# A change to a kernel

A Trainium2 kernel in raw Bass. Each change is traced through the code before it is run; then its result is given, and at the end why.

## The inputs

From the reference program:

~~~python
kernel_name = 'mk_gnn_preln_d2_gnn_r64_27f813'
~~~

The reference program's inputs, by name, type and shape:

~~~text
x: float32 [256, 1024]
src: int32 [8448]
dst: int32 [8448]
edge_weight: float32 [8448]
L0_gnn_W_hh: float32 [2048, 1024]
L0_gnn_b_hh: float32 [1024]
L0_gnn_W_oo: float32 [2048, 1024]
L0_gnn_b_oo: float32 [1024]
L0_gnn_W_ho: float32 [2048, 1024]
L0_gnn_b_ho: float32 [1024]
L0_gnn_W_a: float32 [1024, 1]
L0_gnn_b_a: float32 [1]
L0_gnn_W_hn: float32 [2048, 1024]
L0_gnn_b_hn: float32 [1024]
L0_gnn_W_on: float32 [2048, 1024]
L0_gnn_b_on: float32 [1024]
L1_gnn_bias: float32 [1024]
~~~

## The kernel

This version passes the check below. Parts that the changes do not touch are left out, as marked.

~~~python
import concourse.bass as bass
from concourse import mybir
from contextlib import ExitStack
P = 128
N = 256
NT = N // P
D = 1024
KC = D // P
HALF = 512
E = 8448
ET = E // P
NH = 64
GT = 6
OO_TILES = 5
HO0 = 1 + OO_TILES
HO_TILES = ET - HO0
PAIRS = HO_TILES // (2 * GT)
UNITS = 10
WSLOTS = 4
STEP = WSLOTS
RING = 3
NEG = -3.0e38
EPS = 1e-5
CAST = 1056
def gnn_block(nc, x, edge_ids, dst_row, edge_w, weights, bias_rows, b_oo, w_a, b_a, l1_bias, out):
    f32, f32r, bf16, i32 = mybir.dt.float32, mybir.dt.float32r, mybir.dt.bfloat16, mybir.dt.int32
    ALU = mybir.AluOpType
    ACT = mybir.ActivationFunctionType
    AX = mybir.AxisListType
    h_rows = nc.dram_tensor("h_rows", (N, D), f32, kind="Internal").ap()
    p_ho = nc.dram_tensor("p_ho", (N, D), f32, kind="Internal").ap()
    q_ho = nc.dram_tensor("q_ho", (N, D), f32, kind="Internal").ap()
    p_oo = nc.dram_tensor("p_oo", (N, D), f32, kind="Internal").ap()
    q_oo = nc.dram_tensor("q_oo", (N, D), f32, kind="Internal").ap()
    by_tile = lambda t: t.rearrange("(a p) d -> p a d", p=P)
    ctx = ExitStack()
    with ctx:
        sb = lambda name, shape, dt: ctx.enter_context(nc.sbuf_tensor(name, shape, dt))
        pb = lambda name, shape, dt: ctx.enter_context(nc.psum_tensor(name, shape, dt))
        sem = lambda name: ctx.enter_context(nc.semaphore(name))
        def shared(*makes):
            with ExitStack() as part:
                return [part.enter_context(nc.sbuf_tensor(*m)) for m in makes]
        _, hsh, hsl = shared(("t_low", [P, 2, NT, D], f32), ("hsh", [P, 2, KC, P], f32r),
                             ("hsl", [P, 2, KC, P], f32r))
        T = sb("T", [P, 4, NT, D], f32)
        AT, Wd, h2, h2T = shared(("AT", [P, NT, N], f32), ("Wd", [P, NT, N], f32), ("h2", [P, NT, N], f32),
                                 ("h2T", [P, NT, N], f32))
        W = sb("W", [P, WSLOTS, D], f32)
        Wh = sb("Wh", [P, WSLOTS, D], f32r)
        Wl = sb("Wl", [P, WSLOTS, D], f32r)
        xs = sb("xs", [P, NT, D], f32)
        h = sb("h", [P, NT, D], f32)
        hTh = sb("hTh", [P, KC, N], f32r)
        hTl = sb("hTl", [P, KC, N], f32r)
        G = sb("G", [P, GT, D], f32)
        wa = sb("wa", [P, D], f32)
        brep = sb("brep", [P, D], f32)
        brow = sb("brow", [4, D], f32)
        sel = sb("sel", [4, 4, P], f32)
        ids = sb("ids", [P, ET, 2], i32)
        idf = sb("idf", [P, ET, 2], f32)
        ew = sb("ew", [P, ET], f32)
        ewh = sb("ewh", [P, ET], f32r)
        ewl = sb("ewl", [P, ET], f32r)
        stage_p = sb("stage_p", [P, 2 * GT], i32)
        stage_q = sb("stage_q", [P, 2 * GT], i32)
        stage_h = sb("stage_h", [P, 2], i32)
        dstb = sb("dstb", [P, E], bf16)
        eqT = sb("eqT", [P, 2, NT, GT * P], bf16)
        negm = sb("negm", [P, NT, GT * P], bf16)
        masked = sb("masked", [P, NT, GT * P], bf16)
        ident = sb("ident", [P, P], f32)
        iota = sb("iota", [P, N], f32)
        pid = sb("pid", [P, NT], f32)
        zero = sb("zero", [P, HALF], bf16)
        bar = sb("bar", [P, 1], f32)
        st = sb("st", [P, NT, 2, 6], f32)
# ... lines 79 to 81 left out
        nb = sb("nb", [P, NT], f32)
# ... lines 83 to 91 left out
        exh = sb("exh", [P, GT], f32r)
        exl = sb("exl", [P, GT], f32r)
        ohd = sb("ohd", [P, RING, N], f32r)
        ohs = sb("ohs", [P, RING, N], bf16)
        R = sb("R", [P, RING, 4, N], f32r)
        A = sb("A", [P, NT, N], f32)
        den = sb("den", [P, NT], f32)
        psG = pb("psG", [P, 4, HALF], f32)
        psB = pb("psB", [P, 2, HALF], f32)
        psA = pb("psA", [P, NT, N], f32)
        psW = pb("psW", [P, NT, N], f32)
        psM = psB[:, 0, GT // 2 * P:GT // 2 * P + 3 * GT]
        rowsB = psB[:, :, 0:GT // 2 * P]
        s_x, s_ids, s_ew, s_wa, s_small, s_dstb = map(sem, ("x_in", "ids_in", "ew_in", "wa_in", "small_in", "dstb_in"))
        s_w = [sem(f"w_in{i}") for i in range(WSLOTS)]
        s_hi, s_lo, s_wused = sem("w_high_made"), sem("w_low_made"), sem("w_used")
        s_hTl, s_hsTl = sem("hT_low"), sem("hsT_low")
        s_ohs, s_prod = sem("src_onehot"), sem("src_products")
        s_lb = sem("l1_bias_in")
        s_const, s_pool = sem("const_made"), sem("pool_step")
        s_hst, s_hg = sem("h_stored"), [sem("hsrc_in"), sem("hdst_in")]
        s_tab = [sem("p_ho_stored"), sem("q_ho_stored"), sem("p_oo_stored"), sem("q_oo_stored")]
        s_gp = [sem(f"p_rows{i}") for i in range(GT)]
        s_gq = [sem(f"q_rows{i}") for i in range(GT)]
        s_claim = sem("slot_claimed")
        s_used = sem("rows_used")
        s_v, s_a, s_t = sem("vector_step"), sem("scalar_step"), sem("tensor_step")
        s_h, s_hT, s_hTc = sem("h_made"), sem("hT_made"), sem("hT_copied")
# ... lines 120 to 125 left out
        s_oh, s_ohu = sem("onehot_ready"), sem("onehot_used")
# ... lines 127 to 129 left out
        s_Wd, s_st2, s_sd2, s_nb2, s_h2 = sem("Wd_copied"), sem("var2"), sem("std2"), sem("norm2"), sem("h2_made")
        s_h2T, s_h2Tc, s_y, s_o, s_out = sem("h2T_made"), sem("h2T_copied"), sem("y_made"), sem("out_ready"), sem("out_stored")
        s_var, s_sd, s_nb = sem("var1"), sem("std1"), sem("norm1")
# ... lines 133 to 136 left out
        def _(sp):
            for t in range(NT):
                sp.dma_start(xs[:, t, :], by_tile(x)[:, t, :]).then_inc(s_x, 16)
            sp.dma_start(ids[:, :, :], edge_ids).then_inc(s_ids, 16)
            def load(v, s):
                row = (v * WSLOTS + s) * P
                sp.dma_start(W[:, s, :], weights[bass.ds(row, P), :]).then_inc(s_w[s], 16)
            for s in range(WSLOTS):
                load(0, s)
            sp.dma_start(ew[:, :], edge_w).then_inc(s_ew, 16)
            sp.dma_start(brow[:, :], bias_rows).then_inc(s_small, 16)
            sp.dma_start(bar[:, :], b_a.broadcast_to((P, 1))).then_inc(s_small, 16)
            for s in range(WSLOTS):
                sp.wait_ge(s_lo, s + 1)
                load(1, s)
            sp.dma_start(wa[:, :], w_a.broadcast_to((P, D))).then_inc(s_wa, 16)
            sp.dma_start(brep[:, :], b_oo.broadcast_to((P, D))).then_inc(s_wa, 16)
            with sp.Fori(2, UNITS * KC // WSLOTS) as v:
                for s in range(WSLOTS):
                    sp.wait_ge(s_lo, v * WSLOTS + s + 1 - WSLOTS)
                    load(v, s)
            sp.wait_ge(s_boo, NT)
            sp.dma_start(brep[:, :], l1_bias.broadcast_to((P, D))).then_inc(s_lb, 16)
            for t in range(NT):
                sp.wait_ge(s_o, t + 1)
                sp.dma_start(by_tile(out)[:, t, :], xs[:, t, :]).then_inc(s_out, 16)
            sp.wait_ge(s_out, 16 * NT)
        @block.gpsimd
        def _(pool):
            nc.gpsimd.memset(ident[:, :], 0.0).then_inc(s_pool, 1)
            nc.gpsimd.memset(sel[:, :, :], 0.0).then_inc(s_pool, 1)
            nc.gpsimd.memset(zero[:, :], 0.0)
            nc.gpsimd.memset(epst[:, :], EPS)
# ... lines 170 to 183 left out
            nc.gpsimd.tensor_copy(stage_q[:, :], ids[:, HO0:HO0 + 2 * GT, 1])
            nc.gpsimd.tensor_copy(idf[:, :, :], ids[:, :, :]).then_inc(s_pool, 1)
            pool.wait_ge(s_pool, 3)
            pool.wait_ge(s_hst, 16)
            for c in range(2):
                nc.gpsimd.indirect_dma_start(out=G[:, c, :], out_offset=None, in_=h_rows,
                                             in_offset=bass.IndirectOffsetOnAxis(ap=stage_h[:, c:c + 1], axis=0)
                                             ).then_inc(s_hg[c], 16)
            for c in range(E // CAST):
                pool.dma_start(dstb[:, c * CAST:(c + 1) * CAST],
                               dst_row[:, c * CAST:(c + 1) * CAST].broadcast_to((P, CAST))).then_inc(s_dstb, 16)
            def p_rows(n, slot, table, j):
                nc.gpsimd.indirect_dma_start(out=G[:, slot, :], out_offset=None, in_=table,
                                             in_offset=bass.IndirectOffsetOnAxis(ap=stage_p[:, j:j + 1], axis=0)
                                             ).then_inc(s_gp[slot], 16)
            def q_rows(lap, slot, table, j):
                pool.wait_ge(s_gp[slot], 16 * (lap + 1))
                pool.sem_inc(s_claim, 1)
                nc.gpsimd.indirect_dma_start(out=G[:, slot, :], out_offset=None, in_=table,
                                             in_offset=bass.IndirectOffsetOnAxis(ap=stage_q[:, j:j + 1], axis=0),
                                             compute_op=ALU.add).then_inc(s_gq[slot], 16)
            LAG = 3
            def stage(dst_tile, i, col, count, tile0):
                nc.gpsimd.tensor_copy(dst_tile[:, 0:count], ids[:, bass.ds(tile0, count), col])
            def pair(i, first, last):
                n0 = 2 * GT * i
                for j in range(2 * GT):
                    slot = j % GT
                    if not (first and j < GT):
                        pool.wait_ge(s_used, n0 + j + 1 - GT)
                        pool.sem_inc(s_claim, 1)
                    if first and j == 0:
                        pool.wait_ge(s_tab[0], 16)
                        pool.wait_ge(s_hsT, 4)
                    p_rows(n0 + j, slot, p_ho, j)
                    if j == LAG - 1 and not first:
                        for k in range(GT):
                            pool.wait_ge(s_gq[k], 16 * 2 * i)
                        pool.sem_inc(s_claim, 1)
                        nc.gpsimd.tensor_copy(stage_q[:, :], ids[:, bass.ds(HO0 + n0, 2 * GT), 1]
                                              ).then_inc(s_pool, 1)
                        pool.wait_ge(s_pool, 3 + 2 * i)
                        pool.sem_inc(s_claim, 1)
                    if j >= LAG:
                        if first and j == LAG:
                            pool.wait_ge(s_tab[1], 16)
                        k = j - LAG
                        q_rows(2 * i + k // GT, k % GT, q_ho, k)
                for k in range(2 * GT - LAG, 2 * GT):
                    q_rows(2 * i + k // GT, k % GT, q_ho, k)
                if not last:
                    nc.gpsimd.tensor_copy(stage_p[:, :], ids[:, bass.ds(HO0 + n0 + 2 * GT, 2 * GT), 0]
                                          ).then_inc(s_pool, 1)
                    pool.wait_ge(s_pool, 4 + 2 * i)
                    pool.sem_inc(s_claim, 1)
            pair(0, True, False)
            with pool.Fori(1, PAIRS - 1) as i:
                pair(i, False, False)
            pair(PAIRS - 1, False, True)
            nc.gpsimd.tensor_copy(stage_p[:, 0:OO_TILES], ids[:, 1:HO0, 0]).then_inc(s_pool, 1)
            for k in range(GT):
                pool.wait_ge(s_gq[k], 16 * 2 * PAIRS)
            nc.gpsimd.tensor_copy(stage_q[:, 0:OO_TILES], ids[:, 1:HO0, 1]).then_inc(s_pool, 1)
            pool.wait_ge(s_pool, 3 + 2 * (PAIRS - 1) + 2)
            pool.wait_ge(s_tab[2], 16)
            pool.wait_ge(s_tab[3], 16)
            for j in range(OO_TILES):
                pool.wait_ge(s_used, HO_TILES + j + 1 - GT)
                p_rows(HO_TILES + j, j, p_oo, j)
            for j in range(OO_TILES):
                q_rows(2 * PAIRS, j, q_oo, j)
        @block.scalar
        def _(act):
            steps = [0]
            def done(ins):
                steps[0] += 1
                ins.then_inc(s_a, 1)
                act.wait_ge(s_a, steps[0])
# ... lines 262 to 270 left out
            def high(q, slot, lap, first=False):
                act.wait_ge(s_w[slot], 16 * (lap + 1))
                if not first:
                    act.wait_ge(s_wused, q - WSLOTS + 1)
                nc.scalar.copy(Wh[:, slot, :], W[:, slot, :]).then_inc(s_hi, 1)
            def highs(q0, q1):
                for q in range(q0, q1):
                    high(q, q % WSLOTS, q // WSLOTS, first=q < WSLOTS)
            def evac(u, banks):
                act.wait_ge(s_wused, KC * (u + 1))
                for dst, src in banks:
                    nc.scalar.copy(dst, src).then_inc(s_evac, 1)
            def banks_to(tile):
                return [(tile[:, b // 2, b % 2 * HALF:(b % 2 + 1) * HALF], psG[:, b, :]) for b in range(4)]
# ... lines 285 to 302 left out
            act.wait_ge(s_evac, 8)
            act.dma_start(by_tile(q_ho), T[:, 1, :, :]).then_inc(s_tab[1], 16)
            highs(2 * KC + 3, 4 * KC)
            def exps(g):
                act.wait_ge(s_ed, g + 1)
                nc.scalar.activation(ex[:, :], ed[:, :], ACT.Exp).then_inc(s_ex, 1)
            def products(g, tile0):
                for k in range(GT):
                    act.wait_ge(s_ohs, g * GT + k + 1)
                    col = bass.ds(tile0 + k, 1)
                    for q, val in ((1, exl[:, k:k + 1]), (2, ewh[:, col]), (3, ewl[:, col])):
                        last = nc.scalar.activation(R[:, k % RING, q, :], ohs[:, k % RING, :], ACT.Copy,
                                                    scale=val.bitcast(f32))
                    last.then_inc(s_prod, 1)
            def step(g, q0, tile0):
                for s in range(STEP):
                    high(q0 + s, s, g + 2 * STEP)
                exps(g)
                products(g, tile0)
            step(0, 4 * KC, HO0)
            step(1, 4 * KC + STEP, HO0 + GT)
            act.wait_ge(s_tab[0], 16)
            act.wait_ge(s_tab[1], 16)
            evac(4, banks_to(T[:, 0, :, :]))
            with act.Fori(1, PAIRS - 1) as j:
                for r in range(2):
                    step(2 * j + r, (2 * j + r) * STEP + 4 * KC, HO0 + (2 * j + r) * GT)
                act.wait_ge(s_wused, KC * (j + 5))
                for b in range(4):
                    nc.scalar.copy(T[:, bass.ds(j, 1), b // 2, b % 2 * HALF:(b % 2 + 1) * HALF].rearrange("p a d -> p (a d)"),
                                   psG[:, b, :]).then_inc(s_evac, 1)
            act.dma_start(by_tile(p_oo), T[:, 0, :, :]).then_inc(s_tab[2], 16)
            act.wait_ge(s_boo, NT)
            act.dma_start(by_tile(q_oo), T[:, 1, :, :]).then_inc(s_tab[3], 16)
            g = 2 * PAIRS - 2
            highs(8 * KC, 8 * KC + 6)
            exps(g)
            highs(8 * KC + 6, 9 * KC)
            products(g, HO0 + g * GT)
            act.wait_ge(s_hst, 16)
            evac(8, [(h[0:NH, 0, b * HALF:(b + 1) * HALF], psG[0:NH, b, :]) for b in range(2)])
            highs(9 * KC, 9 * KC + 6)
            exps(g + 1)
            highs(9 * KC + 6, 10 * KC)
            products(g + 1, HO0 + (g + 1) * GT)
            evac(9, [(h[NH:P, 0, b * HALF:(b + 1) * HALF], psG[NH:P, b, :]) for b in range(2)]
                 + banks_to(h)[2:])
            exps(g + 2)
            products(g + 2, 0)
            for j in range(NT):
                act.wait_ge(s_AT, j + 1)
                nc.scalar.copy(AT[:, j, :], psB[:, j, 0:N]).then_inc(s_ATc, 1)
            act.wait_ge(s_ohu, GT * (2 * PAIRS + 1))
            nc.scalar.copy(Wd[:, :, :], psW[:, :, :]).then_inc(s_Wd, 1)
            for t in range(NT):
                act.wait_ge(s_st2, t + 1)
                nc.scalar.activation(sd[:, t:t + 1], mv[:, t, 1:2], ACT.Sqrt, bias=epst[:, 0:1]).then_inc(s_sd2, 1)
                act.wait_ge(s_nb2, t + 1)
                nc.scalar.activation(h2[:, t, :], xs[:, t, 0:N], ACT.Relu, bias=nb[:, t:t + 1],
                                     scale=rs[:, t:t + 1]).then_inc(s_h2, 1)
            for t in range(NT):
                act.wait_ge(s_h2T, t + 1)
# ... lines 365 to 367 left out
        def _(dve):
            steps = [0]
            def chain(ins):
                steps[0] += 1
                ins.then_inc(s_v, 1)
                dve.wait_ge(s_v, steps[0])
            def norm(t, var_sem, sd_sem, nb_sem, count):
                for b in range(2):
                    chain(nc.vector.bn_stats(st[:, t, b, :], xs[:, t, b * HALF:(b + 1) * HALF]))
                nc.vector.bn_aggr(mv[:, t, :], st[:, t, :, :].rearrange("p b s -> p (b s)")).then_inc(var_sem, 1)
            for t in range(NT):
                dve.wait_ge(s_x, 16 * NT)
                norm(t, s_var, None, None, 0)
            dve.wait_ge(s_sd, 1)
            chain(nc.vector.reciprocal(rs[:, :], sd[:, :]))
            nc.vector.scalar_tensor_tensor(out=nb[:, :], in0=mv[:, :, 0], scalar=-1.0, in1=rs[:, :],
                                           op0=ALU.mult, op1=ALU.mult).then_inc(s_nb, 1)
            def low(q, slot):
                dve.wait_ge(s_hi, q + 1)
                nc.vector.tensor_tensor(Wl[:, slot, :], W[:, slot, :], Wh[:, slot, :].bitcast(f32), ALU.subtract
                                        ).then_inc(s_lo, 1)
            def lows(q0, q1):
                for q in range(q0, q1):
                    low(q, q % WSLOTS)
# ... lines 392 to 408 left out
            dve.wait_ge(s_pool, 3)
            dve.wait_ge(s_dstb, E // CAST * 16)
            CH = 13
            def rows(g, par, k0, k1, hh=False):
                for k in range(k0, k1):
                    slot = k
                    dve.wait_ge(s_gq[slot], 16 * (g + 1))
                    nc.vector.scalar_tensor_tensor(out=G[:, slot, :], in0=G[:, slot, :], scalar=0.0, in1=wa[:, :],
                                                   op0=ALU.max, op1=ALU.mult, accum_out=lg[:, par, k:k + 1]
                                                   ).then_inc(s_used, 1)
            def logits(g, par, n_used):
                dve.wait_ge(s_used, n_used)
                nc.vector.tensor_scalar(lg[:, par, :], lg[:, par, :], bar[:, 0:1], None, ALU.add).then_inc(s_lg, 1)
            def post1(g, par, base, tile0):
                for c in range(NT):
                    dve_in = dstb[:, bass.ds(tile0 * P, GT * P)]
                    nc.vector.tensor_scalar(eqT[:, par, c, :], dve_in, pid[:, c:c + 1], None, ALU.is_equal
                                            ).then_inc(s_ind, 1)
                    nc.vector.tensor_scalar(negm[:, c, :], dve_in, pid[:, c:c + 1], NEG, ALU.not_equal, ALU.mult
                                            ).then_inc(s_v, 1)
                dve.wait_ge(s_v, base + 2)
                dve.wait_ge(s_bc, g + 1)
                dve.sem_inc(s_rowsok, 1)
                for c in range(NT):
                    nc.vector.tensor_tensor_reduce(
                        out=masked[:, c, :].rearrange("p (a e) -> p a e", a=2), in0=rowsB,
                        in1=negm[:, c, :].rearrange("p (a e) -> p a e", a=2), scale=1.0,
                        scalar=mx[:, 1 - par, c:c + 1], op0=ALU.add, op1=ALU.max,
                        accum_out=mx[:, par, c:c + 1]).then_inc(s_v, 1)
                dve.wait_ge(s_v, base + 4)
                nc.vector.tensor_tensor(ed[:, GT:GT + NT], mx[:, 1 - par, :], mx[:, par, :], ALU.subtract
                                        ).then_inc(s_v, 1)
                nc.vector.tensor_copy(msp[:, :, 0], mx[:, par, :]).then_inc(s_v, 1)
                dve.wait_ge(s_v, base + 6)
                nc.vector.tensor_tensor(mres[:, 0, :], mx[:, par, :], msp[:, :, 0], ALU.subtract).then_inc(s_v, 1)
                dve.wait_ge(s_v, base + 7)
                nc.vector.tensor_copy(msp[:, :, 1], mres[:, 0, :]).then_inc(s_v, 1)
                dve.wait_ge(s_v, base + 8)
                nc.vector.tensor_tensor(mres[:, 1, :], mres[:, 0, :], msp[:, :, 1], ALU.subtract).then_inc(s_v, 1)
                dve.wait_ge(s_v, base + 9)
                nc.vector.tensor_copy(msp[:, :, 2], mres[:, 1, :]).then_inc(s_m, 1)
            def post2(g, par, base):
                dve.wait_ge(s_mg, g + 1)
                nc.vector.tensor_reduce(mg[:, :], psM.rearrange("p (t s) -> p t s", s=3), AX.X, ALU.add
                                        ).then_inc(s_v, 1)
                dve.wait_ge(s_v, base + 10)
                nc.vector.tensor_tensor(ed[:, 0:GT], lg[:, par, :], mg[:, :], ALU.subtract).then_inc(s_ed, 1)
                dve.wait_ge(s_ex, g + 1)
                nc.vector.tensor_copy(exh[:, :], ex[:, 0:GT]).then_inc(s_v, 1)
                dve.wait_ge(s_v, base + 11)
                nc.vector.tensor_tensor(exl[:, :], ex[:, 0:GT], exh[:, :].bitcast(f32), ALU.subtract
                                        ).then_inc(s_v, 1)
                dve.wait_ge(s_v, base + 12)
            def post3(g, tile0, first):
                for k in range(GT):
                    r = k % RING
                    if not (first and k < RING):
                        dve.wait_ge(s_ohu, g * GT + k + 1 - RING)
                    col = bass.ds(tile0 + k, 1)
                    srcs = idf[:, col, 0]
                    nc.vector.tensor_scalar(ohs[:, r, :], iota[:, :], srcs, None, ALU.is_equal).then_inc(s_ohs, 1)
                    nc.vector.tensor_scalar(ohd[:, r, :], iota[:, :], idf[:, col, 1], None, ALU.is_equal)
                    nc.vector.tensor_scalar(R[:, r, 0, :], iota[:, :], srcs, exh[:, k:k + 1].bitcast(f32),
                                            ALU.is_equal, ALU.mult).then_inc(s_oh, 1)
            def post4(g, base):
                dve.wait_ge(s_ohu, GT * (g + 1))
                for c in range(NT):
                    last = nc.vector.scalar_tensor_tensor(out=A[:, c, :], in0=A[:, c, :],
                                                          scalar=ex[:, GT + c:GT + c + 1], in1=psA[:, c, :],
                                                          op0=ALU.mult, op1=ALU.add)
                last.then_inc(s_acc, 1)
            base0 = steps[0]
            def vbase(g):
                return base0 + g * (CH - 1)
            def step(g, par, first=False, chunks=STEP, tail=False):
                q0 = 4 * KC + g * STEP
                tile0 = HO0 + g * GT
                for k in range(2):
                    if chunks:
                        low(q0 + k, k)
                    rows(g + 1, 1 - par, k, k + 1)
                if not first:
                    dve.wait_ge(s_acc, g)
                post1(g, par, vbase(g), tile0)
                low(q0 + 2, 2)
                rows(g + 1, 1 - par, 2, 4)
                post2(g, par, vbase(g))
                low(q0 + 3, 3)
                rows(g + 1, 1 - par, 4, 5)
                post3(g, tile0, first)
                rows(g + 1, 1 - par, 5, 6)
                logits(g + 1, 1 - par, (g + 2) * GT)
                post4(g, 0)
            for k in range(GT):
                lows(2 * KC + 3 * k - (1 if k == GT - 1 else 0) * 0, min(2 * KC + 3 * k + 3, 4 * KC))
                rows(0, 0, k, k + 1)
            logits(0, 0, GT)
            dve.wait_ge(s_wused, KC * 4)
            nc.vector.scalar_tensor_tensor(out=psG[:, 0:2, :].rearrange("p b d -> p (b d)"),
                                           in0=psG[:, 0:2, :].rearrange("p b d -> p (b d)"), scalar=0.0,
                                           in1=wa[:, :], op0=ALU.max, op1=ALU.mult,
                                           accum_out=lg0[:, 0:1]).then_inc(s_hh, 1)
            step(0, 0, first=True)
            step(1, 1)
            with dve.Fori(1, PAIRS - 1) as j:
                step(2 * j, 0)
                step(2 * j + 1, 1)
            dve.wait_ge(s_evac, 8 + 4 * 2)
            for t in range(NT):
                nc.vector.tensor_tensor(T[:, 1, t, :], T[:, 1, t, :], brep[:, :], ALU.add).then_inc(s_boo, 1)
            g = 2 * PAIRS - 2
            tile0 = HO0 + g * GT
            lows(8 * KC, 8 * KC + 2)
            rows(g + 1, 1, 0, 1)
            lows(8 * KC + 2, 8 * KC + 4)
            rows(g + 1, 1, 1, 2)
            dve.wait_ge(s_acc, g)
            post1(g, 0, vbase(g), tile0)
            lows(8 * KC + 4, 8 * KC + 6)
            rows(g + 1, 1, 2, 4)
            post2(g, 0, vbase(g))
            lows(8 * KC + 6, 9 * KC)
            rows(g + 1, 1, 4, 5)
            post3(g, tile0, False)
            rows(g + 1, 1, 5, 6)
            logits(g + 1, 1, (g + 2) * GT)
            post4(g, 0)
            g = 2 * PAIRS - 1
            tile0 = HO0 + g * GT
            def oo_rows(j0, j1):
                for j in range(j0, j1):
                    dve.wait_ge(s_gq[j], 16 * (2 * PAIRS + 1))
                    nc.vector.scalar_tensor_tensor(out=G[:, j, :], in0=G[:, j, :], scalar=0.0, in1=wa[:, :],
                                                   op0=ALU.max, op1=ALU.mult, accum_out=lg[:, 0, j + 1:j + 2]
                                                   ).then_inc(s_used, 1)
            nc.vector.tensor_copy(lg[:, 0, 0:1], lg0[:, :]).then_inc(s_used, 1)
            lows(9 * KC, 9 * KC + 2)
            oo_rows(0, 1)
# ... lines 547 to 559 left out
            dve.wait_ge(s_acc, g)
            post1(g, 0, vbase(g), 0)
            post2(g, 0, vbase(g))
            post3(g, 0, False)
            post4(g, 0)
            steps[0] = vbase(g + 1)
            dve.wait_ge(s_acc, g + 1)
            chain(nc.vector.tensor_reduce(den[:, :], A[:, :, :], AX.X, ALU.add))
            chain(nc.vector.tensor_scalar(den[:, :], den[:, :], 0.5, None, ALU.max))
            chain(nc.vector.reciprocal(den[:, :], den[:, :]))
            dve.wait_ge(s_evac, 8 + 4 * 4 + 6)
            for t in range(NT):
                dve.wait_ge(s_up, t + 1)
                prod = psG[:, 2 * t:2 * t + 2, :].rearrange("p b d -> p (b d)")
                chain(nc.vector.scalar_tensor_tensor(out=G[:, t, :], in0=prod, scalar=den[:, t:t + 1],
                                                     in1=h[:, t, :], op0=ALU.mult, op1=ALU.add))
                chain(nc.vector.scalar_tensor_tensor(out=xs[:, t, :], in0=G[:, t, :], scalar=0.0, in1=xs[:, t, :],
                                                     op0=ALU.max, op1=ALU.add))
                norm(t, s_st2, None, None, 0)
            for t in range(NT):
                dve.wait_ge(s_sd2, t + 1)
                chain(nc.vector.reciprocal(rs[:, t:t + 1], sd[:, t:t + 1]))
                nc.vector.scalar_tensor_tensor(out=nb[:, t:t + 1], in0=mv[:, t, 0:1], scalar=-1.0,
                                               in1=rs[:, t:t + 1], op0=ALU.mult, op1=ALU.mult).then_inc(s_nb2, 1)
            dve.wait_ge(s_lb, 16)
            for t in range(NT):
                dve.wait_ge(s_h2, t + 1)
                chain(nc.vector.tensor_tensor(xs[:, t, :], xs[:, t, :], brep[:, :], ALU.add))
            for t in range(NT):
                dve.wait_ge(s_y, t + 1)
                nc.vector.tensor_tensor(xs[:, t, 0:N], xs[:, t, 0:N], (psA, psW)[t][:, 0, :], ALU.add).then_inc(s_o, 1)
        @block.tensor
        def _(pe):
            pe.wait_ge(s_const, 1)
# ... lines 594 to 613 left out
            def bias(row, tiles):
                for _, _, bank in tiles:
                    for half in range(2):
                        nc.tensor.matmul(psG[:, bank + half, :], sel[:, row, :],
                                         brow[:, half * HALF:(half + 1) * HALF], start=True, stop=False)
# ... lines 619 to 622 left out
            for r in range(4):
# ... lines 624 to 626 left out
                    pe.wait_ge(s_hsTl, r - 1)
                for q in range(4):
                    k = 4 * (r % 2) + q
                    last = nc.tensor.transpose(psB[:, r % 2, q * P:(q + 1) * P], G[:, r // 2, k * P:(k + 1) * P],
                                               ident[:, :])
                last.then_inc(s_hsT, 1)
            pe.wait_ge(s_small, 32)
            pe.wait_ge(s_evac, 4)
# ... lines 635 to 645 left out
            def spread(g, par):
                pe.wait_ge(s_lg, g + 1)
                for k in range(GT):
                    a, q = divmod(k, GT // 2)
                    last = nc.tensor.matmul(psB[:, a, q * P:(q + 1) * P],
                                            lg[:, par, k:k + 1].broadcast_to((P, P)), ident[:, :],
                                            start=True, stop=True)
                last.then_inc(s_bc, 1)
# ... lines 654 to 675 left out
            def step(g, par, k0, first=False):
                q = 4 * KC + g * STEP
                spread(g, par)
                chunk(q, k0, nodes)
                chunk(q + 1, k0 + 1, nodes)
                edge_max(g, par)
                chunk(q + 2, k0 + 2, nodes)
                sums(g, first)
                chunk(q + 3, k0 + 3, nodes)
# ... lines 685 to 741 left out
def kernel(**inputs):
# ... lines 743 to 746 left out
    D_ = 1024
# ... lines 748 to 765 left out
    aps = [nc.dram_tensor(k, v.shape, mybir.dt.from_np(v.dtype), kind="ExternalInput").ap() for k, v in arrays.items()]
    out = nc.dram_tensor("out", a["x"].shape, mybir.dt.float32, kind="ExternalOutput").ap()
# ... lines 768 to 770 left out
~~~

## The check

Each version is built for the chip and then run in the instruction-level simulator with its race detector on. The run must end, and the outputs must be finite and agree with the reference within bounds. A version can fail by a data race, a semaphore race, a deadlock, NaN or inf, wrong values, a read of memory that it has not written, or a refusal by the build. The simulator fills memory that was never written with NaN and refuses most reads of bytes that still belong to an earlier tile.

## Change 1, to the kernel above

~~~diff
--- before.py
+++ after.py
@@ -19,6 +19,7 @@
 WSLOTS = 4
 STEP = WSLOTS
 RING = 3
+SLOTS = 2 * GT
 NEG = -3.0e38
 EPS = 1e-5
 CAST = 1056
@@ -44,16 +45,15 @@
         _, hsh, hsl = shared(("t_low", [P, 2, NT, D], f32), ("hsh", [P, 2, KC, P], f32r),
                              ("hsl", [P, 2, KC, P], f32r))
         T = sb("T", [P, 4, NT, D], f32)
-        AT, Wd, h2, h2T = shared(("AT", [P, NT, N], f32), ("Wd", [P, NT, N], f32), ("h2", [P, NT, N], f32),
-                                 ("h2T", [P, NT, N], f32))
+        AT, Wd, h2, h2T, x1 = shared(("AT", [P, NT, N], f32), ("Wd", [P, NT, N], f32), ("h2", [P, NT, N], f32),
+                                     ("h2T", [P, NT, N], f32), ("x1", [P, NT, D], f32))
         W = sb("W", [P, WSLOTS, D], f32)
         Wh = sb("Wh", [P, WSLOTS, D], f32r)
         Wl = sb("Wl", [P, WSLOTS, D], f32r)
-        xs = sb("xs", [P, NT, D], f32)
-        h = sb("h", [P, NT, D], f32)
         hTh = sb("hTh", [P, KC, N], f32r)
         hTl = sb("hTl", [P, KC, N], f32r)
-        G = sb("G", [P, GT, D], f32)
+        xs, h = shared(("xs", [P, NT, D], f32), ("h", [P, NT, D], f32))
+        G = sb("G", [P, SLOTS, D], f32)
         wa = sb("wa", [P, D], f32)
         brep = sb("brep", [P, D], f32)
         brow = sb("brow", [4, D], f32)
@@ -69,7 +69,6 @@
         dstb = sb("dstb", [P, E], bf16)
         eqT = sb("eqT", [P, 2, NT, GT * P], bf16)
         negm = sb("negm", [P, NT, GT * P], bf16)
-        masked = sb("masked", [P, NT, GT * P], bf16)
         ident = sb("ident", [P, P], f32)
         iota = sb("iota", [P, N], f32)
         pid = sb("pid", [P, NT], f32)
@@ -111,8 +110,8 @@
         s_const, s_pool = sem("const_made"), sem("pool_step")
         s_hst, s_hg = sem("h_stored"), [sem("hsrc_in"), sem("hdst_in")]
         s_tab = [sem("p_ho_stored"), sem("q_ho_stored"), sem("p_oo_stored"), sem("q_oo_stored")]
-        s_gp = [sem(f"p_rows{i}") for i in range(GT)]
-        s_gq = [sem(f"q_rows{i}") for i in range(GT)]
+        s_gp = [sem(f"p_rows{i}") for i in range(SLOTS)]
+        s_gq = [sem(f"q_rows{i}") for i in range(SLOTS)]
         s_claim = sem("slot_claimed")
         s_used = sem("rows_used")
         s_v, s_a, s_t = sem("vector_step"), sem("scalar_step"), sem("tensor_step")
@@ -157,9 +156,11 @@
                     load(v, s)
             sp.wait_ge(s_boo, NT)
             sp.dma_start(brep[:, :], l1_bias.broadcast_to((P, D))).then_inc(s_lb, 16)
+            sp.wait_ge(s_lo, UNITS * KC)
+            sp.dma_start(x1[:, :, :], by_tile(x)).then_inc(s_lb, 16)
             for t in range(NT):
                 sp.wait_ge(s_o, t + 1)
-                sp.dma_start(by_tile(out)[:, t, :], xs[:, t, :]).then_inc(s_out, 16)
+                sp.dma_start(by_tile(out)[:, t, :], x1[:, t, :]).then_inc(s_out, 16)
             sp.wait_ge(s_out, 16 * NT)
         @block.gpsimd
         def _(pool):
@@ -186,53 +187,51 @@
             pool.wait_ge(s_pool, 3)
             pool.wait_ge(s_hst, 16)
             for c in range(2):
-                nc.gpsimd.indirect_dma_start(out=G[:, c, :], out_offset=None, in_=h_rows,
+                nc.gpsimd.indirect_dma_start(out=G[:, SLOTS - 2 + c, :], out_offset=None, in_=h_rows,
                                              in_offset=bass.IndirectOffsetOnAxis(ap=stage_h[:, c:c + 1], axis=0)
                                              ).then_inc(s_hg[c], 16)
             for c in range(E // CAST):
                 pool.dma_start(dstb[:, c * CAST:(c + 1) * CAST],
                                dst_row[:, c * CAST:(c + 1) * CAST].broadcast_to((P, CAST))).then_inc(s_dstb, 16)
-            def p_rows(n, slot, table, j):
+            def p_rows(slot, table):
                 nc.gpsimd.indirect_dma_start(out=G[:, slot, :], out_offset=None, in_=table,
-                                             in_offset=bass.IndirectOffsetOnAxis(ap=stage_p[:, j:j + 1], axis=0)
+                                             in_offset=bass.IndirectOffsetOnAxis(ap=stage_p[:, slot:slot + 1], axis=0)
                                              ).then_inc(s_gp[slot], 16)
-            def q_rows(lap, slot, table, j):
+            def q_rows(lap, slot, table):
                 pool.wait_ge(s_gp[slot], 16 * (lap + 1))
                 pool.sem_inc(s_claim, 1)
                 nc.gpsimd.indirect_dma_start(out=G[:, slot, :], out_offset=None, in_=table,
-                                             in_offset=bass.IndirectOffsetOnAxis(ap=stage_q[:, j:j + 1], axis=0),
+                                             in_offset=bass.IndirectOffsetOnAxis(ap=stage_q[:, slot:slot + 1], axis=0),
                                              compute_op=ALU.add).then_inc(s_gq[slot], 16)
             LAG = 3
-            def stage(dst_tile, i, col, count, tile0):
-                nc.gpsimd.tensor_copy(dst_tile[:, 0:count], ids[:, bass.ds(tile0, count), col])
             def pair(i, first, last):
-                n0 = 2 * GT * i
-                for j in range(2 * GT):
-                    slot = j % GT
-                    if not (first and j < GT):
-                        pool.wait_ge(s_used, n0 + j + 1 - GT)
+                n0 = SLOTS * i
+                for j in range(SLOTS):
+                    if not first:
+                        pool.wait_ge(s_used, n0 + j + 1 - SLOTS)
                         pool.sem_inc(s_claim, 1)
-                    if first and j == 0:
+                    elif j == 0:
                         pool.wait_ge(s_tab[0], 16)
+                        pool.wait_ge(s_hT, 4)
+                    elif j == SLOTS - 2:
                         pool.wait_ge(s_hsT, 4)
-                    p_rows(n0 + j, slot, p_ho, j)
+                    p_rows(j, p_ho)
                     if j == LAG - 1 and not first:
-                        for k in range(GT):
-                            pool.wait_ge(s_gq[k], 16 * 2 * i)
+                        for k in range(SLOTS):
+                            pool.wait_ge(s_gq[k], 16 * i)
                         pool.sem_inc(s_claim, 1)
-                        nc.gpsimd.tensor_copy(stage_q[:, :], ids[:, bass.ds(HO0 + n0, 2 * GT), 1]
+                        nc.gpsimd.tensor_copy(stage_q[:, :], ids[:, bass.ds(HO0 + n0, SLOTS), 1]
                                               ).then_inc(s_pool, 1)
                         pool.wait_ge(s_pool, 3 + 2 * i)
                         pool.sem_inc(s_claim, 1)
                     if j >= LAG:
                         if first and j == LAG:
                             pool.wait_ge(s_tab[1], 16)
-                        k = j - LAG
-                        q_rows(2 * i + k // GT, k % GT, q_ho, k)
-                for k in range(2 * GT - LAG, 2 * GT):
-                    q_rows(2 * i + k // GT, k % GT, q_ho, k)
+                        q_rows(i, j - LAG, q_ho)
+                for k in range(SLOTS - LAG, SLOTS):
+                    q_rows(i, k, q_ho)
                 if not last:
-                    nc.gpsimd.tensor_copy(stage_p[:, :], ids[:, bass.ds(HO0 + n0 + 2 * GT, 2 * GT), 0]
+                    nc.gpsimd.tensor_copy(stage_p[:, :], ids[:, bass.ds(HO0 + n0 + SLOTS, SLOTS), 0]
                                           ).then_inc(s_pool, 1)
                     pool.wait_ge(s_pool, 4 + 2 * i)
                     pool.sem_inc(s_claim, 1)
@@ -241,17 +240,17 @@
                 pair(i, False, False)
             pair(PAIRS - 1, False, True)
             nc.gpsimd.tensor_copy(stage_p[:, 0:OO_TILES], ids[:, 1:HO0, 0]).then_inc(s_pool, 1)
-            for k in range(GT):
-                pool.wait_ge(s_gq[k], 16 * 2 * PAIRS)
+            for k in range(SLOTS):
+                pool.wait_ge(s_gq[k], 16 * PAIRS)
             nc.gpsimd.tensor_copy(stage_q[:, 0:OO_TILES], ids[:, 1:HO0, 1]).then_inc(s_pool, 1)
             pool.wait_ge(s_pool, 3 + 2 * (PAIRS - 1) + 2)
             pool.wait_ge(s_tab[2], 16)
             pool.wait_ge(s_tab[3], 16)
             for j in range(OO_TILES):
-                pool.wait_ge(s_used, HO_TILES + j + 1 - GT)
-                p_rows(HO_TILES + j, j, p_oo, j)
+                pool.wait_ge(s_used, HO_TILES + j + 1 - SLOTS)
+                p_rows(j, p_oo)
             for j in range(OO_TILES):
-                q_rows(2 * PAIRS, j, q_oo, j)
+                q_rows(PAIRS, j, q_oo)
         @block.scalar
         def _(act):
             steps = [0]
@@ -306,27 +305,30 @@
             def exps(g):
                 act.wait_ge(s_ed, g + 1)
                 nc.scalar.activation(ex[:, :], ed[:, :], ACT.Exp).then_inc(s_ex, 1)
-            def products(g, tile0):
+            def products(g, tile0, parts=(0, 1, 2, 3)):
                 for k in range(GT):
                     act.wait_ge(s_ohs, g * GT + k + 1)
                     col = bass.ds(tile0 + k, 1)
-                    for q, val in ((1, exl[:, k:k + 1]), (2, ewh[:, col]), (3, ewl[:, col])):
+                    for q in parts:
+                        val = (exh[:, k:k + 1], exl[:, k:k + 1], ewh[:, col], ewl[:, col])[q]
                         last = nc.scalar.activation(R[:, k % RING, q, :], ohs[:, k % RING, :], ACT.Copy,
                                                     scale=val.bitcast(f32))
                     last.then_inc(s_prod, 1)
             def step(g, q0, tile0):
-                for s in range(STEP):
-                    high(q0 + s, s, g + 2 * STEP)
                 exps(g)
+                for s in range(STEP - 1):
+                    high(q0 + s, s, g + 2 * STEP + 1)
                 products(g, tile0)
-            step(0, 4 * KC, HO0)
-            step(1, 4 * KC + STEP, HO0 + GT)
+                high(q0 + STEP - 1, STEP - 1, g + 2 * STEP + 1)
+            highs(4 * KC, 4 * KC + STEP)
+            step(0, 4 * KC + STEP, HO0)
+            step(1, 4 * KC + 2 * STEP, HO0 + GT)
             act.wait_ge(s_tab[0], 16)
             act.wait_ge(s_tab[1], 16)
             evac(4, banks_to(T[:, 0, :, :]))
             with act.Fori(1, PAIRS - 1) as j:
                 for r in range(2):
-                    step(2 * j + r, (2 * j + r) * STEP + 4 * KC, HO0 + (2 * j + r) * GT)
+                    step(2 * j + r, (2 * j + r + 1) * STEP + 4 * KC, HO0 + (2 * j + r) * GT)
                 act.wait_ge(s_wused, KC * (j + 5))
                 for b in range(4):
                     nc.scalar.copy(T[:, bass.ds(j, 1), b // 2, b % 2 * HALF:(b % 2 + 1) * HALF].rearrange("p a d -> p (a d)"),
@@ -335,20 +337,20 @@
             act.wait_ge(s_boo, NT)
             act.dma_start(by_tile(q_oo), T[:, 1, :, :]).then_inc(s_tab[3], 16)
             g = 2 * PAIRS - 2
-            highs(8 * KC, 8 * KC + 6)
+            highs(8 * KC + STEP, 8 * KC + 6)
             exps(g)
             highs(8 * KC + 6, 9 * KC)
             products(g, HO0 + g * GT)
-            act.wait_ge(s_hst, 16)
-            evac(8, [(h[0:NH, 0, b * HALF:(b + 1) * HALF], psG[0:NH, b, :]) for b in range(2)])
+            act.wait_ge(s_tab[2], 16)
+            evac(8, [(T[0:NH, 0, 0, b * HALF:(b + 1) * HALF], psG[0:NH, b, :]) for b in range(2)])
             highs(9 * KC, 9 * KC + 6)
             exps(g + 1)
             highs(9 * KC + 6, 10 * KC)
             products(g + 1, HO0 + (g + 1) * GT)
-            evac(9, [(h[NH:P, 0, b * HALF:(b + 1) * HALF], psG[NH:P, b, :]) for b in range(2)]
-                 + banks_to(h)[2:])
+            evac(9, [(T[NH:P, 0, 0, b * HALF:(b + 1) * HALF], psG[NH:P, b, :]) for b in range(2)]
+                 + banks_to(T[:, 0, :, :])[2:])
             exps(g + 2)
-            products(g + 2, 0)
+            products(g + 2, 0, parts=(2, 3))
             for j in range(NT):
                 act.wait_ge(s_AT, j + 1)
                 nc.scalar.copy(AT[:, j, :], psB[:, j, 0:N]).then_inc(s_ATc, 1)
@@ -358,7 +360,7 @@
                 act.wait_ge(s_st2, t + 1)
                 nc.scalar.activation(sd[:, t:t + 1], mv[:, t, 1:2], ACT.Sqrt, bias=epst[:, 0:1]).then_inc(s_sd2, 1)
                 act.wait_ge(s_nb2, t + 1)
-                nc.scalar.activation(h2[:, t, :], xs[:, t, 0:N], ACT.Relu, bias=nb[:, t:t + 1],
+                nc.scalar.activation(h2[:, t, :], x1[:, t, 0:N], ACT.Relu, bias=nb[:, t:t + 1],
                                      scale=rs[:, t:t + 1]).then_inc(s_h2, 1)
             for t in range(NT):
                 act.wait_ge(s_h2T, t + 1)
@@ -371,13 +373,13 @@
                 steps[0] += 1
                 ins.then_inc(s_v, 1)
                 dve.wait_ge(s_v, steps[0])
-            def norm(t, var_sem, sd_sem, nb_sem, count):
+            def norm(rows, t, var_sem):
                 for b in range(2):
-                    chain(nc.vector.bn_stats(st[:, t, b, :], xs[:, t, b * HALF:(b + 1) * HALF]))
+                    chain(nc.vector.bn_stats(st[:, t, b, :], rows[:, t, b * HALF:(b + 1) * HALF]))
                 nc.vector.bn_aggr(mv[:, t, :], st[:, t, :, :].rearrange("p b s -> p (b s)")).then_inc(var_sem, 1)
             for t in range(NT):
                 dve.wait_ge(s_x, 16 * NT)
-                norm(t, s_var, None, None, 0)
+                norm(xs, t, s_var)
             dve.wait_ge(s_sd, 1)
             chain(nc.vector.reciprocal(rs[:, :], sd[:, :]))
             nc.vector.scalar_tensor_tensor(out=nb[:, :], in0=mv[:, :, 0], scalar=-1.0, in1=rs[:, :],
@@ -409,10 +411,10 @@
             dve.wait_ge(s_pool, 3)
             dve.wait_ge(s_dstb, E // CAST * 16)
             CH = 13
-            def rows(g, par, k0, k1, hh=False):
+            def rows(lap, par, k0, k1):
                 for k in range(k0, k1):
-                    slot = k
-                    dve.wait_ge(s_gq[slot], 16 * (g + 1))
+                    slot = par * GT + k
+                    dve.wait_ge(s_gq[slot], 16 * (lap + 1))
                     nc.vector.scalar_tensor_tensor(out=G[:, slot, :], in0=G[:, slot, :], scalar=0.0, in1=wa[:, :],
                                                    op0=ALU.max, op1=ALU.mult, accum_out=lg[:, par, k:k + 1]
                                                    ).then_inc(s_used, 1)
@@ -431,7 +433,7 @@
                 dve.sem_inc(s_rowsok, 1)
                 for c in range(NT):
                     nc.vector.tensor_tensor_reduce(
-                        out=masked[:, c, :].rearrange("p (a e) -> p a e", a=2), in0=rowsB,
+                        out=negm[:, c, :].rearrange("p (a e) -> p a e", a=2), in0=rowsB,
                         in1=negm[:, c, :].rearrange("p (a e) -> p a e", a=2), scale=1.0,
                         scalar=mx[:, 1 - par, c:c + 1], op0=ALU.add, op1=ALU.max,
                         accum_out=mx[:, par, c:c + 1]).then_inc(s_v, 1)
@@ -459,17 +461,20 @@
                 nc.vector.tensor_tensor(exl[:, :], ex[:, 0:GT], exh[:, :].bitcast(f32), ALU.subtract
                                         ).then_inc(s_v, 1)
                 dve.wait_ge(s_v, base + 12)
-            def post3(g, tile0, first):
+            def post3(g, tile0, first, parts=()):
                 for k in range(GT):
                     r = k % RING
                     if not (first and k < RING):
                         dve.wait_ge(s_ohu, g * GT + k + 1 - RING)
                     col = bass.ds(tile0 + k, 1)
-                    srcs = idf[:, col, 0]
-                    nc.vector.tensor_scalar(ohs[:, r, :], iota[:, :], srcs, None, ALU.is_equal).then_inc(s_ohs, 1)
-                    nc.vector.tensor_scalar(ohd[:, r, :], iota[:, :], idf[:, col, 1], None, ALU.is_equal)
-                    nc.vector.tensor_scalar(R[:, r, 0, :], iota[:, :], srcs, exh[:, k:k + 1].bitcast(f32),
-                                            ALU.is_equal, ALU.mult).then_inc(s_oh, 1)
+                    nc.vector.tensor_scalar(ohs[:, r, :], iota[:, :], idf[:, col, 0], None, ALU.is_equal
+                                            ).then_inc(s_ohs, 1)
+                    for q in parts:
+                        val = (exh[:, k:k + 1], exl[:, k:k + 1])[q]
+                        nc.vector.tensor_scalar(R[:, r, q, :], iota[:, :], idf[:, col, 0], val.bitcast(f32),
+                                                ALU.is_equal, ALU.mult)
+                    nc.vector.tensor_scalar(ohd[:, r, :], iota[:, :], idf[:, col, 1], None, ALU.is_equal
+                                            ).then_inc(s_oh, 1)
             def post4(g, base):
                 dve.wait_ge(s_ohu, GT * (g + 1))
                 for c in range(NT):
@@ -480,27 +485,27 @@
             base0 = steps[0]
             def vbase(g):
                 return base0 + g * (CH - 1)
-            def step(g, par, first=False, chunks=STEP, tail=False):
+            def step(g, j, par, first=False):
                 q0 = 4 * KC + g * STEP
                 tile0 = HO0 + g * GT
+                nxt = (j + par, 1 - par)
                 for k in range(2):
-                    if chunks:
-                        low(q0 + k, k)
-                    rows(g + 1, 1 - par, k, k + 1)
+                    low(q0 + k, k)
+                    rows(*nxt, k, k + 1)
                 if not first:
                     dve.wait_ge(s_acc, g)
                 post1(g, par, vbase(g), tile0)
                 low(q0 + 2, 2)
-                rows(g + 1, 1 - par, 2, 4)
+                rows(*nxt, 2, 4)
                 post2(g, par, vbase(g))
                 low(q0 + 3, 3)
-                rows(g + 1, 1 - par, 4, 5)
+                rows(*nxt, 4, 5)
                 post3(g, tile0, first)
-                rows(g + 1, 1 - par, 5, 6)
+                rows(*nxt, 5, 6)
                 logits(g + 1, 1 - par, (g + 2) * GT)
                 post4(g, 0)
             for k in range(GT):
-                lows(2 * KC + 3 * k - (1 if k == GT - 1 else 0) * 0, min(2 * KC + 3 * k + 3, 4 * KC))
+                lows(2 * KC + 3 * k, min(2 * KC + 3 * k + 3, 4 * KC))
                 rows(0, 0, k, k + 1)
             logits(0, 0, GT)
             dve.wait_ge(s_wused, KC * 4)
@@ -508,36 +513,36 @@
                                            in0=psG[:, 0:2, :].rearrange("p b d -> p (b d)"), scalar=0.0,
                                            in1=wa[:, :], op0=ALU.max, op1=ALU.mult,
                                            accum_out=lg0[:, 0:1]).then_inc(s_hh, 1)
-            step(0, 0, first=True)
-            step(1, 1)
+            step(0, 0, 0, first=True)
+            step(1, 0, 1)
             with dve.Fori(1, PAIRS - 1) as j:
-                step(2 * j, 0)
-                step(2 * j + 1, 1)
+                step(2 * j, j, 0)
+                step(2 * j + 1, j, 1)
             dve.wait_ge(s_evac, 8 + 4 * 2)
             for t in range(NT):
                 nc.vector.tensor_tensor(T[:, 1, t, :], T[:, 1, t, :], brep[:, :], ALU.add).then_inc(s_boo, 1)
             g = 2 * PAIRS - 2
             tile0 = HO0 + g * GT
             lows(8 * KC, 8 * KC + 2)
-            rows(g + 1, 1, 0, 1)
+            rows(PAIRS - 1, 1, 0, 1)
             lows(8 * KC + 2, 8 * KC + 4)
-            rows(g + 1, 1, 1, 2)
+            rows(PAIRS - 1, 1, 1, 2)
             dve.wait_ge(s_acc, g)
             post1(g, 0, vbase(g), tile0)
             lows(8 * KC + 4, 8 * KC + 6)
-            rows(g + 1, 1, 2, 4)
+            rows(PAIRS - 1, 1, 2, 4)
             post2(g, 0, vbase(g))
             lows(8 * KC + 6, 9 * KC)
-            rows(g + 1, 1, 4, 5)
+            rows(PAIRS - 1, 1, 4, 5)
             post3(g, tile0, False)
-            rows(g + 1, 1, 5, 6)
+            rows(PAIRS - 1, 1, 5, 6)
             logits(g + 1, 1, (g + 2) * GT)
             post4(g, 0)
             g = 2 * PAIRS - 1
             tile0 = HO0 + g * GT
             def oo_rows(j0, j1):
                 for j in range(j0, j1):
-                    dve.wait_ge(s_gq[j], 16 * (2 * PAIRS + 1))
+                    dve.wait_ge(s_gq[j], 16 * (PAIRS + 1))
                     nc.vector.scalar_tensor_tensor(out=G[:, j, :], in0=G[:, j, :], scalar=0.0, in1=wa[:, :],
                                                    op0=ALU.max, op1=ALU.mult, accum_out=lg[:, 0, j + 1:j + 2]
                                                    ).then_inc(s_used, 1)
@@ -560,7 +565,7 @@
             dve.wait_ge(s_acc, g)
             post1(g, 0, vbase(g), 0)
             post2(g, 0, vbase(g))
-            post3(g, 0, False)
+            post3(g, 0, False, parts=(0, 1))
             post4(g, 0)
             steps[0] = vbase(g + 1)
             dve.wait_ge(s_acc, g + 1)
@@ -568,26 +573,26 @@
             chain(nc.vector.tensor_scalar(den[:, :], den[:, :], 0.5, None, ALU.max))
             chain(nc.vector.reciprocal(den[:, :], den[:, :]))
             dve.wait_ge(s_evac, 8 + 4 * 4 + 6)
+            dve.wait_ge(s_lb, 32)
             for t in range(NT):
                 dve.wait_ge(s_up, t + 1)
                 prod = psG[:, 2 * t:2 * t + 2, :].rearrange("p b d -> p (b d)")
                 chain(nc.vector.scalar_tensor_tensor(out=G[:, t, :], in0=prod, scalar=den[:, t:t + 1],
-                                                     in1=h[:, t, :], op0=ALU.mult, op1=ALU.add))
-                chain(nc.vector.scalar_tensor_tensor(out=xs[:, t, :], in0=G[:, t, :], scalar=0.0, in1=xs[:, t, :],
+                                                     in1=T[:, 0, t, :], op0=ALU.mult, op1=ALU.add))
+                chain(nc.vector.scalar_tensor_tensor(out=x1[:, t, :], in0=G[:, t, :], scalar=0.0, in1=x1[:, t, :],
                                                      op0=ALU.max, op1=ALU.add))
-                norm(t, s_st2, None, None, 0)
+                norm(x1, t, s_st2)
             for t in range(NT):
                 dve.wait_ge(s_sd2, t + 1)
                 chain(nc.vector.reciprocal(rs[:, t:t + 1], sd[:, t:t + 1]))
                 nc.vector.scalar_tensor_tensor(out=nb[:, t:t + 1], in0=mv[:, t, 0:1], scalar=-1.0,
                                                in1=rs[:, t:t + 1], op0=ALU.mult, op1=ALU.mult).then_inc(s_nb2, 1)
-            dve.wait_ge(s_lb, 16)
             for t in range(NT):
                 dve.wait_ge(s_h2, t + 1)
-                chain(nc.vector.tensor_tensor(xs[:, t, :], xs[:, t, :], brep[:, :], ALU.add))
+                chain(nc.vector.tensor_tensor(x1[:, t, :], x1[:, t, :], brep[:, :], ALU.add))
             for t in range(NT):
                 dve.wait_ge(s_y, t + 1)
-                nc.vector.tensor_tensor(xs[:, t, 0:N], xs[:, t, 0:N], (psA, psW)[t][:, 0, :], ALU.add).then_inc(s_o, 1)
+                nc.vector.tensor_tensor(x1[:, t, 0:N], x1[:, t, 0:N], (psA, psW)[t][:, 0, :], ALU.add).then_inc(s_o, 1)
         @block.tensor
         def _(pe):
             pe.wait_ge(s_const, 1)
~~~

### Trace

1. Hunks in order.
- Constants: `SLOTS = 2 * GT` = 12.
- Buffers: `x1` joins the group laid under `W`. `xs` and `h` move under `G`. `G` grows to 12 slots. `masked` is dropped.
- Semaphores: `s_gp` and `s_gq` become lists of 12.
- sync: reloads `x` into `x1` on `s_lb`; the output leaves from `x1`.
- gpsimd: h gathers go to `G[:, SLOTS - 2 + c, :]`; `p_rows`, `q_rows` and `pair` use one lap per pair; `s_hsT` moves to j = 10; an `s_hT` wait is new at j = 0.
- scalar: `products` also makes part 0; `high` runs one step ahead; units 8 and 9 evacuate to `T[:, 0]`.
- vector: `rows` indexes by lap and parity; `negm` is written in place; `post3` has `parts`; the tail uses `x1` and `T[:, 0]`.
- tensor: no line in the diff.

2. Layout. `shared` leaves its ExitStack before the next `sb`, so the group's bytes are reused by what follows. AT, Wd, h2 and h2T take 4 × 2 KiB and `x1` 8 KiB: 16 KiB, exactly `W`, with `x1` on W slots 2 and 3. `xs` is G slots 0 and 1; `h` is G slots 2 and 3.

3. Space. `G` 24 → 48 KiB, `xs` and `h` −16 KiB, `masked` −3 KiB: +5 KiB net. Large printed tensors in bytes: T 32768, W/Wh/Wl 49152, hTh/hTl 16384, G 49152, wa/brep/brow 12288, sel 2048, making 161792. ids through stages come to 1952. dstb 16896, eqT 6144, negm 3072, ident 512, iota 1024, zero 1024, ohd 3072, ohs 1536, R 12288, A 2048 and small ones about 164 make 47780. The sum is 211524. The Trainium skill's SBUF page gives about 208 KiB usable, leaving about 1,300 bytes for lines 79 to 91, whose visible uses (`mv`, `sd`, `lg`, `mx`, `ed`, `ex`) are tens of bytes each. It appears to fit.

4. x1. Does the reload overwrite a `W` chunk still in use? `sp.wait_ge(s_lo, UNITS * KC)` is 80, the last `low`; each `low` waits `s_hi`, so the scalar reads are finished too. `s_lb` gets 16 + 16 and its only wait is 32, the full total, so partial counts of two DMAs cannot satisfy it early. The later `x1` add waits `s_h2`, after the scalar read. Clean.

5. Residual in T[:, 0]. The scalar engine waits `s_tab[2] >= 16`, so the p_oo store has read it. Evacuation count: 8 + 4 + 3·4 + 2 + 4 = 30, which equals `8 + 4 * 4 + 6`. The vector read therefore follows every piece.

6. Scalar reorder. `high` for step g takes q = 32 + 4(g+1) + s, lap g + 9 = `g + 2 * STEP + 1`. For g = 0: q = 36..39, lap 9. For g = 7: q = 64..67, and the tail starts at `8 * KC + STEP` = 68. s = 0..2 need chunks q − 4, which the tensor `step` issues before `sums`; s = 3 needs the chunk after `sums`, and it now stands after `products`. No cycle in the printed order (bodies of chunk, edge_max and sums are left out).

7. Part 0 on scalar. `exh` is written and awaited (`base + 12` covers the later `exl`) before `post3` raises `s_ohs`. In the next step `exh` is rewritten only after `post4` has waited `s_ohu`. The last group has DVE making (0, 1) and ACT (2, 3), disjoint. The in-place `negm` reads and writes the same elements at the same index, and is rebuilt by the next `post1`.

8. Pool laps. PAIRS = 5. Pair 0 fills 12 slots without `s_used`. Pair 1, j = 0 waits `s_used >= 1`, the first row used; pair 4, j = 11 waits 48. DVE: `step(g, j, par)` awaits lap j + par, parity 1 − par: g = 0 → lap 0, slots 6..11; g = 1 → lap 1, slots 0..5; g = 7 → lap 4, slots 0..5. The tail uses lap 4, slots 6..11. The oo part waits 16·6. These agree.

9. The h gather. Who reads `G[:, 10]` and `G[:, 11]`? The tensor block still has
`nc.tensor.transpose(psB[:, r % 2, ...], G[:, r // 2, k * P:(k + 1) * P], ident)`.
For r = 0, 1 it reads slot 0; for r = 2, 3 slot 1. The gathers for `stage_h` now write slots 10 and 11, which nothing reads as h rows. Slots 0 and 1 hold `xs`, the raw x rows, until the first p_rows gathers land. So `hsT` is made from x, or from gathered p_ho rows, and never from h of the chosen nodes.

10. Is the stale read at least ordered against the gathers? Formerly slot 0 was first refilled after `pool.wait_ge(s_hsT, 4)`, and slot 1 after that. Now at j = 0 the pool waits only `s_tab[0] >= 16` and `s_hT >= 4`, then issues `p_rows(0, p_ho)`; j = 1 and 2 add no wait, and `s_hsT` is met first at j = 10. Does `s_tab[0]` imply the hs transposes? Right after `last.then_inc(s_hsT, 1)` the tensor queue has `pe.wait_ge(s_small, 32)` and `pe.wait_ge(s_evac, 4)`. Four evacuations must come from matmuls issued earlier, so unit 0 stands before that wait and, with nothing but waits between, before or ahead of the transposes. The p_ho store can thus complete while the transposes, themselves waiting on `s_hg` and `s_hsTl`, have not run.

11. Another path? `s_hT` counts the transposes of h itself. `s_tab[1]` is awaited at j = 3, after slots 0 to 2 were issued, so it cannot order them. `s_gp` and `s_gq` follow the gathers. Nothing on the pool queue before `p_rows(0)` or `p_rows(1)` depends on `s_hsT`. The gather writes into `G[:, 0]` and `G[:, 1]` and the tensor reads of the same bytes are unordered.

12. The old bytes of slots 2 and 3 (`h`) are protected: `s_hst` and `s_hT` are awaited before p_rows(2). For slots 0 and 1, the x reads by vector and scalar lead to `h` and so to `s_hT`.

13. Weighing. The wrong operand in step 9 spoils the hs product, the hh logit (`lg0`) and the output on any schedule, but it shows only when outputs are compared. The unordered access of steps 10 and 11 concerns the same line and is met far earlier, when the first pair's gathers start; an ordering-based race detector should report it there. No NaN source or build refusal appears. Forecast: failure by a data race on `G` slots 0 and 1, with wrong values the fallback if the detector did not object.

Verdict before the run: it fails with a data race (chance of passing: 4 in 100).

### Result

The version failed with a data race.

~~~text
RaceCondition: Single-core race (core 0)
WRITE(G) without proper synchronization with prior op READ(G) which is PE instruction #114, but this WRITE is only synchronized with PE instructions through #113. The current op is SDMA packets on SWDGE queue 0 (qPoolDynamic) engines 0,1,2,3,4,5,6,7,8,9,10,11,12,13,14,15 (#10 on engine 0).
Prior Instruction I-2449 :  PE Matmult wait:S[hsrc_in]>=16 out=[dt.float32@psB_set:[[1024, 128], [1, 128]]] in=[dt.float32@ident_set:[[128, 128], [1, 128]], dt.float32@G_set:[[12288, 128], [1, 128]]] start_tensor_calc=True stop_tensor_calc=True is_transpose=True tile_size=(128, 128) tile_position=(0, 0) 
Current Instruction I-176 :  PL DMACopy out=[dt.float32@G_set:[[12288, 128], [1, 1024]]] in=[dt.float32@p_ho_set:[[1024, 256], [1, 1024]], dt.int32@stage_p_set:[[12, 128], [1, 1]], R[Pool_last_index_174]] queue=qPoolDynamic mode=Copy oob_is_err=True cce_op=AluOpType.bypass single_packet=False ant_dge_precooked=False  update:S[p_rows0]+=16
~~~

## Trying a fix

Steps 9 to 11 found it: PE #114, waiting `hsrc_in>=16`, is an hs transpose still reading `G[:, r // 2, ...]`; I-176, updating `p_rows0`, is the slot 0 gather, ordered only through #113. The transposes must read slots 10 and 11, which `s_hsT` already guards.

~~~diff
--- before.py
+++ after.py
@@ -633,5 +633,5 @@
                 for q in range(4):
                     k = 4 * (r % 2) + q
-                    last = nc.tensor.transpose(psB[:, r % 2, q * P:(q + 1) * P], G[:, r // 2, k * P:(k + 1) * P],
+                    last = nc.tensor.transpose(psB[:, r % 2, q * P:(q + 1) * P], G[:, SLOTS - 2 + r // 2, k * P:(k + 1) * P],
                                                ident[:, :])
                 last.then_inc(s_hsT, 1)
~~~

The transposes now read the slots that the `stage_h` gathers write, and `p_rows` reaches slots 10 and 11 only after `s_hsT >= 4`. No count or size changes. The first gathers into slots 0 to 3 then rely on `s_hT >= 4` covering the reads of `xs` and `h`, whose increments stand in left-out lines. A second fault in the lap counts, `x1` or the residual in `T[:, 0]` could still surface, but the printed counts agree. Chance of passing: 85 in 100.

The patched version passed the check.

The pass shows that the printed edit ends the report and that the outputs agree with the reference. It cures the fault: the transposes get the gathered h rows, and the wait at j = 10 covers their last reads. No order is added, and nothing of the change is given up. The version was not run on a chip. The forecast's `s_hT` cover for `xs` and `h` rests on left-out increments. No other printed place needs mending.

## Why change 1 failed

The rule that decides the case comes from the code and the message: a gather that refills a slot must be ordered after the last reader of that slot, and that reader must use the slot its data was gathered into.

Before the change the h gathers and the transposes used the same slots 0 and 1, and `pool.wait_ge(s_hsT, 4)` stood before the first `p_rows`. Slot 1 had the same gap after the change (not run).

A chip would be harmed: by the code, slots 0 and 1 hold x rows or gathered table rows, never the h rows needed, whatever the timing.

The trace in hindsight. Steps 9 to 11 decided it, and they hold on the deciding point.

Step 3 is slightly off. "small ones about 164" recounts to 172 for the printed small tensors, so the sum is 211532 and the room about 1,300 bytes. This does not touch the finding.

Step 10's order of unit 0 before the transposes was inferred over left-out lines; the message agrees with it. Steps 3 and 6 also leaned on unseen lines; the pass of the patched version settles that the layout fits and that the reorder ends in the simulator.

To carry over. When a staging area moves to other slots of a buffer, list every reader by its index expression. Check that the wait guarding the refill still precedes the first write to the slots those readers actually use.
